# A change to a kernel

A Trainium2 kernel in raw Bass. Each change is traced through the code before it is run; then its result is given, and at the end why.

## The inputs

From the reference program:

~~~python
kernel_name = 'mk_macaron_d1_jaxref_r4_9f8d67'
~~~

The reference program's inputs, by name, type and shape:

~~~text
L0_attn_x: float32 [1, 4096, 256]
L0_attn_Wq: float32 [256, 256]
L0_attn_bq: float32 [256]
L0_attn_Wk: float32 [256, 256]
L0_attn_bk: float32 [256]
L0_attn_Wv: float32 [256, 256]
L0_attn_bv: float32 [256]
L0_attn_Wo: float32 [256, 256]
L0_attn_bo: float32 [256]
L0_ffn_router_weight: float32 [256, 8]
L0_ffn_gate_up_proj: float32 [8, 256, 512]
L0_ffn_gate_up_proj_bias: float32 [8, 512]
L0_ffn_down_proj: float32 [8, 256, 256]
L0_ffn_down_proj_bias: float32 [8, 256]
~~~

## The kernel

This version passes the check below. Parts that the changes do not touch are left out, as marked.

~~~python
from contextlib import ExitStack
import concourse.bass as bass
from concourse import mybir
ALU = mybir.AluOpType
ACT = mybir.ActivationFunctionType
AX = mybir.AxisListType
F32 = mybir.dt.float32
F32R = mybir.dt.float32r
BF16 = mybir.dt.bfloat16
I32 = mybir.dt.int32
U32 = mybir.dt.uint32
P = 128
T, H = 4096, 256
NT = T // P
NG = NT // 2
KC = H // P
E, I = 8, 256
# ... lines 18 to 22 left out
NS = T * TOPK // P + E
NP = NS // 2
FULL = T * TOPK // P + E - 1
RING = 4
QC = 8
QK = QC // 2
NQC = NQ // QC
PAD = 16
LIMIT, ALPHA = 7.0, 1.702
EPS = 1e-5
GLU_LIMIT = 6.9999536
MASKED = -3.0e38
SKIP = 16384.0
# ... lines 36 to 41 stand in the diff
C_P = C_SIN + NT * ROT
C_EPS = C_P + 2
C_E = C_EPS + 1
NCONST = C_E + E
NB = H
Q32, Q64 = 32, 64
# ... lines 48 to 53 stand in the diff
def repeat(eng, count, body):
    body(0)
    with eng.Fori(1, count) as it:
        body(it)
def stages(eng, step):
    for g in range(4):
        step(g, g, 0)
    with eng.Fori(1, NG // 4 - 1) as it:
        for j in range(4):
            step(it * 4 + j, j, it)
    for g in range(NG - 4, NG):
        step(g, g % 4, g // 4)
class Steps:
    def __init__(self, eng, sem, passed):
        self.eng, self.sem, self.passed, self.n, self.done_in_body = eng, sem, passed, 0, 0
    def hold(self):
        self.eng.sem_inc(self.passed, 1)
    def mark(self, ins):
        self.n = self.n + 1
        self.done_in_body += 1
        ins.then_inc(self.sem, 1)
        return self.n
    def need(self, n):
        self.eng.wait_ge(self.sem, n)
    def done(self, ins):
        self.need(self.mark(ins))
# ... lines 80 to 99 left out
def build(nc, x, Wq, bq, Wk, bk, Wv, bv, Wo, bo, Wr, Wup, bup, Wdn, bdn, consts, out):
# ... lines 101 to 103 left out
    def sem(name):
        return ctx.enter_context(nc.semaphore(name))
    def scratch(name, shape, dt=F32):
        return nc.dram_tensor(name, shape, dt).ap()
    with ctx:
# ... lines 109 to 121 left out
        xT = [sb(f"xT_{h}", [P, 2, 2, KC, P], F32R) for h in ("hi", "lo")]
# ... lines 123 to 133 left out
        slot_gate = sb("slot_gate", [P, RING, 2], F32)
# ... lines 135 to 141 left out
        work = sb("work", [P, WORK], F32)
        ps = ctx.enter_context(nc.psum_tensor("ps", [P, 8, 512], F32))
        ident = cst[:, C_ID:C_ID + P]
        def area(at, *shape, dt=F32):
# ... lines 146 to 148 left out
            words = n // 2 if dt is BF16 else n
            assert at + words <= WORK
            v = work[:, at:at + words]
            if dt is not F32:
# ... lines 153 to 170 left out
        xg = area(0, RING, 2, H + 1)
# ... lines 172 to 174 left out
        ysb = area(4616, RING, 2, H)
# ... lines 176 to 194 left out
        bstage = area(2304, NB)
        x_loaded = [sem(f"x_loaded{c}") for c in range(4)]
        consts_loaded = sem("consts_loaded")
        router_loaded = sem("router_loaded")
        out_w_loaded = sem("out_w_loaded")
        raw_loaded = [sem(f"raw_loaded{e}") for e in range(RAW)]
        xn_odd = sem("xn_odd")
        logits_made, logit_T_made, logits_turned_made = sem("logits_made"), sem("logit_T_made"), sem("logits_turned_made")
        raw_hi = sem("raw_hi")
        raw_lo = sem("raw_lo")
        folded = sem("folded")
        up_hi = sem("up_hi")
        qk_loaded, qk_folded, qk_hi, qk_lo = sem("qk_loaded"), sem("qk_folded"), sem("qk_hi"), sem("qk_lo")
# ... lines 208 to 214 stand in the diff
        pool_step = sem("pool_step")
        pool_passed = sem("pool_passed")
        dve_passed = sem("dve_passed")
        class Norm:
            def __init__(self, n):
                s = self.s = lambda name: sem(f"{name}{n}")
                self.var, self.sd, self.norm_in, self.xn = s("var"), s("sd"), s("norm_in"), s("xn")
                self.x_T, self.x_hi, self.x_lo = s("x_T"), s("x_hi"), s("x_lo")
        class Layer(Norm):
            def __init__(self, n):
                super().__init__(n)
                s = self.s
                self.xn_stored = [s(f"xn_stored_{j}") for j in range(2 if n else 4)]
# ... lines 228 to 232 left out
                self.hot_used, self.routed = s("hot_used"), s("routed")
                self.ones_in = s("ones_in")
                self.gathered = [s(f"gathered_{k}") for k in range(RING)]
                self.scattered = [s(f"scattered_{k}") for k in range(RING)]
                self.gu, self.glu, self.act = s("gu"), s("glu"), s("act")
                self.a_T, self.a_hi, self.a_lo = s("a_T"), s("a_hi"), s("a_lo")
                self.y_ps, self.y_sb = s("y_ps"), s("y_sb")
                self.y_loaded = [s(f"y_loaded_{j}") for j in range(4 if n else 2)]
                self.y_used = s("y_used")
        L = [Layer(0), Layer(1)]
        A = Norm(2)
        qk_ps, qk_sb, rot_parts, rot_done = sem("qk_ps"), sem("qk_sb"), sem("rot_parts"), sem("rot_done")
        rot_cos, g_used = sem("rot_cos"), sem("g_used")
        q_stored = [sem("q_stored_a"), sem("q_stored_b")]
        q_loaded = [sem(f"q_loaded_{j}") for j in range(4)]
        mid_pe, mid_dve, m_hi, m_lo = sem("mid_pe"), sem("mid_dve"), sem("m_hi"), sem("m_lo")
        q_T, q_hi, q_lo, o_ps, x_done = sem("q_T"), sem("q_hi"), sem("q_lo"), sem("o_ps"), sem("x_done")
        out_stored = sem("out_stored")
        block = ctx.enter_context(nc.Block())
        x_v = x.rearrange("b (p i) h -> p (b i) h", p=P)
        out_v = out.rearrange("b (p i) h -> p (b i) h", p=P)
        xn_v = [d.rearrange("(p i) h -> p i h", p=P) for d in xn_dram]
# ... lines 255 to 260 stand in the diff
                    area(w, 2, QK, NS * 2, dt=BF16).rearrange("p v k (j r) -> p v k j r", r=2))
        @block.sync
        def _(sp):
            sp.dma_start(cst[:, :], consts).then_inc(consts_loaded, 16)
            def load_x(c):
                sp.dma_start(xs[:, 8 * c:8 * c + 8, :], x_v[:, 8 * c:8 * c + 8, :]).then_inc(x_loaded[c], 16)
            sp.dma_start(up_bias[:, :], bup).then_inc(consts_loaded, 16)
            for c in range(4):
                load_x(c)
            def load_raw(e):
                if e >= RAW:
                    sp.wait_ge(raw_lo, e - RAW + 1)
# ... lines 273 to 279 stand in the diff
                             Wdn[e].rearrange("(c p) f -> p c f", p=P)).then_inc(loaded, 16)
            sp.wait_ge(bias_in, 1)
            sp.wait_ge(iotas_made, 1)
            def load_folded(dst, w, w_bias, loaded):
                sp.dma_start(dst[:, 1, :], w[P:2 * P, :]).then_inc(loaded, 16)
                sp.dma_start(dst[1:P, 0, :], w[1:P, :]).then_inc(loaded, 16)
                sp.dma_start(dst[0:1, 0, :], w_bias.rearrange("(a o) -> a o", a=1)).then_inc(loaded, 16)
            def store_xn(g):
                sp.wait_ge(L[0].xn, g + 1)
                sp.wait_ge(xn_odd, g + 1)
                sp.dma_start(pair(xn_v[0], g)[:, :, 0:H - 1], xn_f[g % 4][:, :, 1:H]).then_inc(L[0].xn_stored[g % 4], 16)
            stored = 0
            for e in range(E):
                while stored < STORES_AHEAD[e]:
                    store_xn(stored)
                    stored += 1
# ... lines 296 to 302 stand in the diff
            sp.dma_start(first_row[:, 1, 0:H], Wv[0:1, :].to_broadcast([P, H])).then_inc(qk_loaded, 16)
            def wait_scattered(n):
                for k in range(RING):
                    sp.wait_ge(L[n].scattered[k], 16 * sum(halves(s) for s in range(k, NP, RING)))
            wait_scattered(0)
            for b in range(2):
                sp.dma_start(ybuf[:, b], pair(y_v[0], b)).then_inc(L[0].y_loaded[b], 16)
            sp.wait_ge(qk_lo, 1)
            load_folded(wv, Wv, bv, out_w_loaded)
            sp.dma_start(wo, Wo.rearrange("(c p) o -> p c o", p=P)).then_inc(out_w_loaded, 16)
            with sp.Fori(0, NG // 2 - 1) as it:
                for b in range(2):
                    g = it * 2 + b
                    sp.wait_ge(L[0].y_used, g + 1)
                    sp.dma_start(ybuf[:, b], pair(y_v[0], g + 2)).then_inc(L[0].y_loaded[b], 16)
            for b in range(2):
                sp.wait_ge(q_stored[b], 16 * (NG // 2))
            sp.wait_ge(g_used, NG)
            for j in range(4):
                sp.dma_start(qin[:, j], pair(q_dram, j)).then_inc(q_loaded[j], 16)
            with sp.Fori(0, NG // 4 - 1) as it:
                for j in range(4):
                    g = it * 4 + j
                    sp.wait_ge(q_T, g + 1)
                    sp.dma_start(qin[:, j], pair(q_dram, g + 4)).then_inc(q_loaded[j], 16)
            wait_scattered(1)
            for j in range(4):
                sp.dma_start(ybuf[:, j], pair(y_v[1], j)).then_inc(L[1].y_loaded[j], 16)
            def finish(g, j, more):
                sp.wait_ge(L[1].y_used, g + 1)
                if more:
                    sp.dma_start(ybuf[:, j], pair(y_v[1], g + 4)).then_inc(L[1].y_loaded[j], 16)
                sp.dma_start(pair(out_v, g), pair(xs, g)).then_inc(out_stored, 16)
            with sp.Fori(0, NG // 4 - 1) as it:
                for j in range(4):
                    finish(it * 4 + j, j, True)
            for j in range(4):
                finish(NG - 4 + j, j, False)
            sp.wait_ge(out_stored, 16 * NG)
        @block.gpsimd
        def _(pool):
            st = Steps(pool, pool_step, pool_passed)
            st.done(nc.gpsimd.memset(wr[:, :, :], 0.0))
            pool.dma_start(wr[:, :, P - E:P], Wr.rearrange("(c p) e -> p c e", p=P)).then_inc(router_loaded, 16)
            numbers_v = numbers[:, :].rearrange("p (n k) -> p n k", k=2)
            def make_iotas():
                for k, (dst, n, pattern, base) in enumerate((
                        (iotaS, P, [[1, P], [0, 2]], 0),
                        (iotaJ, NS, [[1, NS], [0, 2]], 0),
# ... lines 352 to 358 stand in the diff
                for a in range(KC):
                    for f in range(0, dst.shape[-1], H):
                        ins = nc.gpsimd.tensor_tensor(dst[:, a, f:f + H], src[:, a, f:f + H],
                                                      hi[:, a, f:f + H].bitcast(F32), ALU.subtract)
                return ins
            for e in range(E):
                pool.wait_ge(up_hi, KC * (e + 1))
                low(up_w[1][:, :, e, :], raws[e % RAW][:, 0:KC * F].rearrange("p (c f) -> p c f", c=KC), up_w[0][:, :, e, :])
                pool.wait_ge(raw_hi, e + 1)
                low(dn_w[1][:, :, e, :], raws[e % RAW][:, KC * F:KC * (F + H)].rearrange("p (c f) -> p c f", c=KC),
                    dn_w[0][:, :, e, :]).then_inc(raw_lo, 1)
            def experts(n):
                l = L[n]
                for stored in l.xn_stored:
                    pool.wait_ge(stored, 16 * (NG // len(l.xn_stored)))
                pool.wait_ge(l.gates_stored, 16)
                pool.wait_ge(l.hot_used, NQC)
                nc.gpsimd.memset(xg[:, :, :, 0:1], 1.0).then_inc(l.ones_in, 1)
                pool.wait_ge(l.routed, 1)
                def gather(s):
                    k = s % RING
# ... lines 380 to 390 stand in the diff
                                                oob_is_err=False).then_inc(l.scattered[k], 16)
                for s in range(RING):
# ... lines 393 to 399 stand in the diff
                for s in range(NP - 2, NP):
                    scatter(s)
            experts(0)
            pool.wait_ge(qk_hi, 1)
            low(qk_w[1], qk_raw, qk_w[0]).then_inc(qk_lo, 1)
            def first_pass(g, j, it):
                if isinstance(g, int) and g >= NG - 2:
                    return
                v = qk[:, j % 2].rearrange("p u (h j c) -> p u h j c", j=HD // 2, c=2)
                pool.wait_ge(rot_cos, g + 1)
                pool.wait_ge(rot_parts, g + 1)
                r, i = v[:, :, :, 0:ROT, 0], v[:, :, :, 0:ROT, 1]
                nc.gpsimd.tensor_tensor(r, r, rotr, ALU.subtract)
# ... lines 413 to 421 left out
        def _(act):
            def high_up(e, c):
                act.wait_ge(folded, e + 1)
                nc.scalar.activation(up_w[0][:, c, e, :], raws[e % RAW][:, c * F:(c + 1) * F], ACT.Copy).then_inc(up_hi, 1)
            def high_down(e):
                nc.scalar.activation(dn_w[0][:, :, e, :],
                                     raws[e % RAW][:, KC * F:KC * (F + H)].rearrange("p (c f) -> p c f", c=KC),
                                     ACT.Copy).then_inc(raw_hi, 1)
# ... lines 430 to 451 left out
            def span_normalise(g):
# ... lines 453 to 455 left out
                wait(act, L[0].xn_stored[g % 4], 16 * (g // 4))
# ... lines 457 to 459 left out
            def xn_out(l, n, g, b):
                act.wait_ge(l.xn_T, g + 1)
                if n == 1:
                    act.dma_start(pair(xn_v[n], g)[:, :, 0:H - 1], xn_r[:, b, :, 1:H]).then_inc(l.xn_stored[b], 16)
                wait(act, logits_made, n * NG + g - 1)
                nc.scalar.activation(xTf[:, b], ps[:, b, :].rearrange("p (c u t) -> p c u t", u=2, c=KC),
                                     ACT.Copy).then_inc(l.xn_Tsb, 1)
            def logits_out(n):
                act.wait_ge(logits_made, n * NG + NG)
                nc.scalar.activation(logit_T, ps[:, 6, 0:2 * P].rearrange("p (u t) -> p u t", u=2),
                                     ACT.Copy).then_inc(logit_T_made, 1)
            def norm_step(l, n, g, b):
                if n == 1 and not (isinstance(g, int) and g == NG - 1):
                    sqrt_var(l, 1 - b, g + 1)
# ... lines 474 to 480 stand in the diff
            span_normalise(1)
            for g in range(NG):
                if g % 4 == 1 and g + 3 < NG:
                    span_sqrt(g // 4 + 1)
                if g + 2 < NG:
                    span_normalise(g + 2)
                norm_step(L[0], 0, g, g % 2)
                if g in WEIGHTS_AT:
                    high_parts(WEIGHTS_AT[g])
            logits_out(0)
            high_parts(6)
            def gates(n):
# ... lines 493 to 495 left out
                act.wait_ge(l.gated, 1)
                act.dma_start(xn_v[n][:, :, H - 1:H], first_gate[:, :, None],
                              allow_slow_non_contiguous=True).then_inc(l.gates_stored, 16)
                if n == 0:
                    high_parts(7)
                for ch in range(NQC):
                    act.wait_ge(l.hot_tile, ch + 1)
                    if ch >= 2:
                        act.wait_ge(l.hot_used, ch - 1)
                    _, ht, values = hot(ch % 2)
                    nc.scalar.activation(values[:, 1], ht, ACT.Copy, scale=cst[:, C_P:C_P + 1]).then_inc(l.hot_hi, 1)
                    if ch == 1:
# ... lines 508 to 515 stand in the diff
                def a_hi(s, b):
                    act.wait_ge(l.a_T, s + 1)
                    wait(act, l.y_ps, s - 1)
                    n = halves(s)
                    nc.scalar.activation(aTb[b][0][:, 0:n],
                                         ps[:, 6, :].rearrange("p (u c t) -> p u c t", u=2, c=KC)[:, 0:n], ACT.Copy).then_inc(l.a_hi, 1)
                def half_glu(s, b, u):
                    if u == 0:
                        wait(act, l.act, s - 1)
                    act.wait_ge(l.gu, s * 2 + u + 1)
                    nc.scalar.activation(glu[:, b, u, :],
                                         ps[:, 2 + 2 * b + u, :].rearrange("p (f c) -> p f c", c=2)[:, :, 0],
                                         ACT.Gelu_apprx_sigmoid).then_inc(l.glu, 1)
# ... lines 529 to 539 stand in the diff
                        x_hi(s + 1, 1 - b)
                    half_glu(s, b, 0)
                    if halves(s) == 2:
                        half_glu(s, b, 1)
# ... lines 544 to 550 stand in the diff
                def body(it):
                    for d in range(RING):
                        step(it * RING + 1 + d, d, it)
                body(0)
# ... lines 555 to 565 stand in the diff
            nc.scalar.activation(qk_w[0][:, :, :], qk_raw, ACT.Copy).then_inc(qk_hi, 1)
            def xT_high(g, b):
                act.wait_ge(A.x_T, g + 1)
                nc.scalar.activation(xT[0][:, b], ps[:, b, :].rearrange("p (u c t) -> p u c t", u=2, c=KC),
                                     ACT.Copy).then_inc(A.x_hi, 1)
            def qk_out(g, b, k):
                wait(act, q_stored[b], 16 * k)
                wait(act, g_used, g - 1)
                for u in range(2):
                    act.wait_ge(qk_ps, g * 2 + u + 1)
                    ins = nc.scalar.activation(qk[:, b, u, :], ps[:, 2 + 2 * b + u, :], ACT.Copy)
                ins.then_inc(qk_sb, 1)
            def scale_cos(g, b):
                act.wait_ge(qk_sb, g + 1)
                for u in range(2):
                    w = qk[:, b, u, :].rearrange("p (h j c) -> p h j c", j=HD // 2, c=2)
                    ins = nc.scalar.activation(w[:, :, 0, :], w[:, :, 0, :], ACT.Copy,
# ... lines 583 to 587 left out
            def first_pass(g, j, it):
                b, static = j % 2, isinstance(g, int)
                if not (static and g >= NG):
                    wait(act, g_used, g - 3)
# ... lines 592 to 606 left out
            def q_high(g, b):
                act.wait_ge(q_T, g + 1)
                nc.scalar.activation(xT[0][:, b], ps[:, 2 + b, :].rearrange("p (u c t) -> p u c t", u=2, c=KC),
                                     ACT.Copy).then_inc(q_hi, 1)
# ... lines 611 to 613 left out
            nc.scalar.activation(qk_w[0][:, :, 0:H], ps[:, 4, :].rearrange("p (a o) -> p a o", a=KC),
                                 ACT.Copy).then_inc(m_hi, 1)
            q_high(2, 0)
            sqrt_var(L[1], 0, 0)
            def second_pass(g, j, it):
                b = j % 2
                static = isinstance(g, int)
# ... lines 621 to 628 left out
        def _(pe):
            def transpose4(bank, src, n=2):
                for u in range(n):
                    for c in range(KC):
                        k = (u * KC + c) * P
                        ins = nc.tensor.transpose(ps[:, bank, k:k + P], src[:, u, c * P:(c + 1) * P], ident)
# ... lines 635 to 645 left out
            def xn_transpose(l, g):
                pe.wait_ge(l.xn, g + 1)
                src = xn_r[:, g % 2] if l is L[1] else xn_f[g % 4]
                for u in range(2):
                    if l is L[0] and u == 1:
                        pe.wait_ge(xn_odd, g + 1)
                    for c in range(KC):
                        k = (c * 2 + u) * P
                        ins = nc.tensor.transpose(ps[:, g % 2, k:k + P], src[:, u, c * P:(c + 1) * P], ident)
# ... lines 655 to 664 left out
            def logits_turned(n):
                pe.wait_ge(logit_T_made, n + 1)
                by_tile = ps[:, 4, 0:NT * E].rearrange("p (g u e) -> p u g e", u=2, e=E)
                for u in range(2):
                    ins = nc.tensor.transpose(by_tile[:, u], logit_T[:, u, :], ident)
# ... lines 670 to 677 left out
            def route(l):
# ... lines 679 to 684 left out
                for c in range(NQC):
# ... lines 686 to 694 left out
                    if c == 0:
                        pe.wait_ge(l.name_col, 1)
                        nc.tensor.matmul(ps[0:1, 5, 0:P], name_col[:, 0:1], ident, start=True,
                                         stop=True).then_inc(l.names_T, 1)
            def keep_running(count):
                for _ in range(count):
                    nc.tensor.transpose(ps[:, 4, 0:P], ident, ident)
            names = [[pe.alloc_register(f"expert_{k}{u}") for u in range(2)] for k in range(RING)]
            def experts(l):
                keep_running(50)
                pe.wait_ge(l.routed, 1)
                pe.wait_ge(raw_lo, E)
                pe.wait_ge(raw_hi, E)
                pe.wait_ge(l.ones_in, 1)
                def load_names(s, k):
                    pe.load(names[k], expert[0:1, bass.ds(s * 2, 2)])
# ... lines 711 to 721 stand in the diff
                                      up_w[1][:, c, bass.ds(e, 1), :], c == KC - 1, start=c == 0)
                    ins.then_inc(l.gu, 1)
                def a_transpose(s, b):
                    pe.wait_ge(l.act, s + 1)
                    wait(pe, l.a_lo, s)
# ... lines 727 to 735 stand in the diff
                                          dn_w[0][:, c, bass.ds(e[u], 1), :], dn_w[1][:, c, bass.ds(e[u], 1), :],
                                          c == KC - 1)
                    ins.then_inc(l.y_ps, 1)
                def step(s, d, it):
                    b, last = (1 + d) % 2, isinstance(s, int) and s + 1 >= NP
                    if not last:
                        x_transpose(s + 1, 1 - b, (d + 2) % RING, it + (d + 2) // RING)
                    e = named((d + 1) % RING)
                    up(s, b, 0, e[0])
                    if not last:
                        load_names(s + 1, (d + 2) % RING)
                    if halves(s) == 2:
                        up(s, b, 1, e[1])
                    a_transpose(s - 1, 1 - b)
                    if not (isinstance(s, int) and s < 2):
# ... lines 751 to 758 stand in the diff
                up(0, 0, 1, e[1])
                pe.wait_ge(bias_split, 1)
                def body(it):
# ... lines 762 to 772 stand in the diff
            def a_in(g, j):
                pe.wait_ge(A.xn, g + 1)
                transpose4(j % 2, xn_a[:, j]).then_inc(A.x_T, 1)
            def project(g, b):
                for u in range(2):
                    o = ps[:, 2 + 2 * b + u, :]
                    if u == 0:
                        pe.wait_ge(A.x_lo, g + 1)
                    for c in range(KC):
                        ins = product(o, xT[0][:, b, u, c, :], xT[1][:, b, u, c, :], qk_w[0][:, c, :], qk_w[1][:, c, :],
                                      c == KC - 1, start=c == 0)
                    ins.then_inc(qk_ps, 1)
            def key_sums(g, j, first=False, last=False):
# ... lines 786 to 792 left out
            def first_pass(g, j, it):
                static = isinstance(g, int)
# ... lines 795 to 798 left out
                if static and g == 0:
                    keep_running(12)
                if not (static and g < 3):
                    key_sums(g - 3, (j + 1) % 4, first=static and g == 3, last=static and g == NG + 2)
            keep_running(80)
# ... lines 804 to 824 left out
            def attend(g, b):
                for u in range(2):
                    o = ps[:, 4 + b, u * H:(u + 1) * H]
                    if u == 0:
                        wait(pe, x_done, g - 1)
# ... lines 830 to 832 left out
                    for a in range(KC):
                        ins = product(o, xT[0][:, b, u, a, :], xT[1][:, b, u, a, :], qk_w[0][:, a, 0:H],
# ... lines 835 to 841 left out
            def second_pass(g, j, it):
                b, static = j % 2, isinstance(g, int)
# ... lines 844 to 857 left out
        def _(dve):
# ... lines 859 to 865 left out
            def make_select():
                st.done(v.tensor_tensor(rows, ident[:, 0:E + 1], ident[:, Q32:Q32 + E + 1], ALU.add))
                st.done(v.tensor_tensor(rows, rows, ident[:, Q64:Q64 + E + 1], ALU.add))
                st.done(v.tensor_copy(select[:, :, :], rows[:, :, None].to_broadcast([P, E + 1, P])))
                st.done(v.tensor_scalar(not_first, cst[:, C_P:C_P + 1], 1.0, -1.0, ALU.min, ALU.mult))
            def split_biases():
                dve.wait_ge(bias_loaded, 16 * 6)
                st.done(v.tensor_copy(biases[:, :], bstage))
                st.done(v.tensor_tensor(bstage, bstage, biases[:, :], ALU.subtract))
                for q in (Q32, Q64):
                    st.done(v.tensor_copy(biases[q:q + 32, :], bstage[q:q + 32]))
                st.done(v.tensor_tensor(bstage[Q64:Q64 + 32], bstage[Q64:Q64 + 32], biases[Q64:Q64 + 32, :], ALU.subtract))
                v.tensor_copy(biases[Q64:Q64 + 32, :], bstage[Q64:Q64 + 32]).then_inc(bias_split, 1)
            def shift_up_bias():
# ... lines 880 to 886 stand in the diff
                v.tensor_tensor(w[:, 1, :], w[:, 1, :], row, ALU.subtract)
                return v.scalar_tensor_tensor(out=w[:, 0, :], in0=row, scalar=not_first, in1=w[:, 0, :],
                                              op0=ALU.mult, op1=ALU.add)
            mv = [[sbmv[:, 4 * b + 2 * u:4 * b + 2 * u + 2] for u in range(2)] for b in range(2)]
            def moment(b, c):
                return sbmv[:, 4 * b:4 * b + 4].rearrange("p (u c) -> p u c", c=2)[:, :, c]
            def moments(l, g, b):
                st.hold()
                for u in range(2):
                    ins = v.bn_stats(bst[:, b, u, :], xs[:, bass.ds(g * 2 + u, 1), :].rearrange("p a h -> p (a h)"))
                st.done(ins)
                st.hold()
                for u in range(2):
                    ins = v.bn_aggr(mv[b][u], bst[:, b, u, :])
                ins.then_inc(l.var, 1)
            def inverse(l, g, b):
                dve.wait_ge(l.sd, g + 1)
                return st.mark(v.reciprocal(small[:, 12 + 2 * b:14 + 2 * b], small[:, 8 + 2 * b:10 + 2 * b]))
            def normalise(l, dst, g, b, inverted):
                st.need(inverted)
                for u in range(2):
                    ins = v.tensor_scalar(dst[:, u, 0:H], xs[:, bass.ds(g * 2 + u, 1), :].rearrange("p a h -> p (a h)"),
                                          mv[b][u][:, 0:1], small[:, 12 + 2 * b + u:13 + 2 * b + u],
                                          ALU.subtract, ALU.mult)
                ins.then_inc(l.xn, 1)
            def scale_and_shift(l, g, b):
                wait(dve, l.xn, g - 1)
# ... lines 914 to 963 left out
            def span_normalise(g):
                c, t = g // 4, 2 * (g % 4) + 1
                dve.wait_ge(L[0].norm_in, c + 1)
                wait(dve, L[0].xn_T, g - 3)
                wait(dve, L[0].xn_stored[g % 4], 16 * (g // 4))
# ... lines 969 to 1003 left out
            def route(n):
# ... lines 1005 to 1018 left out
                v.tensor_tensor(small[:, 16:16 + NT], top[:, 1, :], top[:, 0, :], ALU.subtract).then_inc(l.gap, 1)
# ... lines 1020 to 1060 left out
                st.done(v.scalar_tensor_tensor(out=nam[:, 1, :], in0=ps[:, 3, NS:2 * NS], scalar=float(NQ // 2),
                                               in1=nam[:, 1, :], op0=ALU.mult, op1=ALU.add))
                st.done(v.tensor_scalar(nam[:, 0, :], nam[:, 1, :], 0.0, SKIP, ALU.is_equal, ALU.mult))
                v.scalar_tensor_tensor(out=sidx[:, :], in0=nam[:, 1, :], scalar=-1.0, in1=nam[:, 0, :],
                                       op0=ALU.add, op1=ALU.add)
                st.done(v.tensor_scalar(gidx[:, :], nam[:, 1, :], -1.0, 0.0, ALU.add, ALU.max))
                st.done(v.tensor_single_scalar(gidx[:, :], gidx[:, :], 1, ALU.logical_shift_right))
                dve.wait_ge(l.names, 1)
                v.engine_nop().then_inc(l.routed, 1)
                st.done(v.tensor_single_scalar(parity[:, :], sidx[:, :], 1, ALU.bitwise_and))
                st.done(v.tensor_copy(second[:, :], parity[:, :]))
                st.done(v.tensor_scalar(sign[:, :], second[:, :], -1.0, 0.5, ALU.mult, ALU.add))
                st.done(v.tensor_scalar(second[:, :], second[:, :], 0.5, None, ALU.mult))
# ... lines 1074 to 1086 stand in the diff
                def a_lo(s, b):
                    dve.wait_ge(l.a_hi, s + 1)
                    n = halves(s)
                    v.tensor_tensor(aTb[b][1][:, 0:n],
                                    ps[:, 6, :].rearrange("p (u c t) -> p u c t", u=2, c=KC)[:, 0:n],
                                    aTb[b][0][:, 0:n].bitcast(F32), ALU.subtract).then_inc(l.a_lo, 1)
                def clip(s, b, u):
                    if u == 0:
                        wait(dve, l.act, s)
                    dve.wait_ge(l.glu, s * 2 + u + 1)
                    return v.tensor_scalar(upv[:, u, :],
                                           ps[:, 2 + 2 * b + u, :].rearrange("p (f c) -> p f c", c=2)[:, :, 1],
                                           1.0 - LIMIT, 1.0 + LIMIT, ALU.max, ALU.min)
                def activate(s, b, between=None):
                    n = halves(s)
                    ins = clip(s, b, 0)
                    if between is not None:
                        between()
                    if n == 2:
                        ins = clip(s, b, 1)
# ... lines 1107 to 1113 stand in the diff
                    if not (isinstance(s, int) and s + 1 >= NP):
                        x_lo(s + 1, 1 - b, (d + 2) % RING)
                    activate(s, b)
                    a_lo(s - 1, 1 - b)
                def body(it):
                    for d in range(RING):
                        step(it * RING + 1 + d, d)
                st.loop((NP - 1) // RING, RING, body)
# ... lines 1122 to 1129 stand in the diff
                def add(c):
                    return v.tensor_tensor(pair(xs, g), pair(xs, g), ybuf[:, j, :, c, :], ALU.add)
                first = st.mark(add(0))
                if between is not None:
                    between()
                st.need(first)
                add(1).then_inc(l.y_used, 1)
            route(0)
            experts(L[0])
            def xT_low(g, b):
                dve.wait_ge(A.x_hi, g + 1)
                v.tensor_tensor(xT[1][:, b], ps[:, b, :].rearrange("p (u c t) -> p u c t", u=2, c=KC),
                                xT[0][:, b].bitcast(F32), ALU.subtract).then_inc(A.x_lo, 1)
            def rotate(g, b):
                dve.wait_ge(qk_sb, g + 1)
                wait(dve, rot_done, g)
# ... lines 1146 to 1150 left out
            def rotate_whole(g, b):
# ... lines 1152 to 1161 left out
                v.tensor_tensor(r, r, rotr, ALU.subtract)
                v.tensor_tensor(i, i, roti, ALU.add).then_inc(rot_done, 1)
            def first_pass(g, j, it):
                b, static = j % 2, isinstance(g, int)
# ... lines 1166 to 1186 left out
            def q_low(g, b):
                dve.wait_ge(q_hi, g + 1)
                v.tensor_tensor(xT[1][:, b], ps[:, 2 + b, :].rearrange("p (u c t) -> p u c t", u=2, c=KC),
                                xT[0][:, b].bitcast(F32), ALU.subtract).then_inc(q_lo, 1)
# ... lines 1191 to 1198 left out
            v.tensor_tensor(qk_w[1][:, :, 0:H], ps[:, 4, :].rearrange("p (a o) -> p a o", a=KC),
                            qk_w[0][:, :, 0:H].bitcast(F32), ALU.subtract).then_inc(m_lo, 1)
# ... lines 1201 to 1207 left out
            def second_pass(g, j, it):
                b, static = j % 2, isinstance(g, int)
# ... lines 1210 to 1213 left out
                wait(dve, l1.xn_stored[b], 16 * k)
# ... lines 1215 to 1264 left out
~~~

## The check

Each version is built for the chip and then run in the instruction-level simulator with its race detector on. The run must end, and the outputs must be finite and agree with the reference within bounds. A version can fail by a data race, a semaphore race, a deadlock, NaN or inf, wrong values, a read of memory that it has not written, or a refusal by the build. The simulator fills memory that was never written with NaN and refuses most reads of bytes that still belong to an earlier tile. The race detector takes semaphore waits and drains, with what follows from them, as order. Queue order serves between TensorE's matmuls and transposes, except in the row-tile case below; on another engine it does not order a compute instruction's write after an earlier compute instruction's read, whatever the distance. It also counts as data races, when nothing orders them, two engines on one PSUM bank and 32-partition quadrant, reads included; two matmuls from different row tiles of one tiling mode into one bank and quadrant; and two Pool instructions in which different Q7 cores both read or both write the same 16 partitions, the cores being counted from each operand's start partition. A wait on an engine's compute instruction covers its earlier compute instructions. Most reads of SBUF or PSUM bytes last written under another tensor's name are refused, padding included.

## Change 1, to the kernel above

~~~diff
--- before.py
+++ after.py
@@ -36,6 +36,7 @@
 WEIGHTS_AT = {3: 0, 6: 1, 9: 2, 11: 3, 13: 4, 15: 5}
 STORES_AHEAD = {0: 0, 1: 1, 2: 3, 3: 6, 4: 8, 5: 10, 6: 12, 7: 15}
 RAW = 3
+SPLIT = 16
 C_ID, C_UP, C_BLK = 0, P, 2 * P
 C_COS = 3 * P
 C_SIN = C_COS + NT
@@ -48,6 +49,10 @@
 WORK = 8192
 def halves(s):
     return min(2, FULL - 2 * s) if isinstance(s, int) else 2
+def turned(s):
+    return s + 2
+def evicted(s, u):
+    return s + 1 if isinstance(s, int) and s < NP - 3 else NP - 3 + 2 * (s - NP + 3) + u + 1
 def wait(eng, sem, n):
     if not (isinstance(n, int) and n <= 0):
         eng.wait_ge(sem, n)
@@ -208,7 +213,7 @@
         bias_in = sem("bias_in")
         bias_loaded = sem("bias_loaded")
         bias_split = sem("bias_split")
-        bias_zeroed = sem("bias_zeroed")
+        first_tile_in = sem("first_tile_in")
         consts_made = sem("consts_made")
         iotas_made = sem("iotas_made")
         dve_step = sem("dve_step")
@@ -255,6 +260,8 @@
         y_v = [d.rearrange("(p i k) h -> p i k h", p=P, k=TOPK) for d in y_dram]
         def pair(v, g):
             return v[:, bass.ds(g * 2, 2)]
+        def y_bank(s):
+            return {NP - 3: 0, NP - 1: 1}.get(s, 7) if isinstance(s, int) else 7
         def hot(b):
             h, j, w = ((0, 512, 800), (6208, 6720, 1376))[b]
             return (area(h, QK, P, 2, dt=BF16), area(j, QK, NS, 2, dt=BF16),
@@ -273,7 +280,8 @@
                 up = raws[e % RAW][:, 0:KC * F].rearrange("p (c f) -> p c f", c=KC)
                 loaded = raw_loaded[e % RAW]
                 sp.dma_start(up[:, 1, :], Wup[e, P:2 * P, :]).then_inc(loaded, 16)
-                sp.dma_start(up[1:P, 0, :], Wup[e, 1:P, :]).then_inc(loaded, 16)
+                sp.dma_start(up[SPLIT:P, 0, :], Wup[e, SPLIT:P, :]).then_inc(loaded, 16)
+                sp.dma_start(up[1:SPLIT, 0, :], Wup[e, 1:SPLIT, :]).then_inc(loaded, 16)
                 sp.dma_start(up[0:1, 0, :], up_bias[e:e + 1, :]).then_inc(loaded, 16)
                 sp.dma_start(first_rows[e % RAW], Wup[e, 0:1, :].to_broadcast([P, F])).then_inc(loaded, 16)
                 sp.dma_start(raws[e % RAW][:, KC * F:KC * (F + H)].rearrange("p (c f) -> p c f", c=KC),
@@ -296,7 +304,7 @@
                 load_raw(e)
             for g in range(stored, NG):
                 store_xn(g)
-            sp.wait_ge(L[0].routed, 1)
+            sp.wait_ge(L[0].x_T, turned(RING))
             for w, w_bias, c in ((Wq, bq, 0), (Wk, bk, H)):
                 load_folded(qk_raw[:, :, c:c + H], w, w_bias, qk_loaded)
                 sp.dma_start(first_row[:, 0, c:c + H], w[0:1, :].to_broadcast([P, H])).then_inc(qk_loaded, 16)
@@ -352,7 +360,7 @@
                         (numbers_v, NQ // 2, [[2, NQ // 2], [1, 2]], 1))):
                     st.done(nc.gpsimd.iota(iint[:, 0:n * 2], pattern=pattern, base=base, channel_multiplier=0))
                     st.done(nc.gpsimd.tensor_copy(dst[:, :, :], iint[:, 0:n * 2].rearrange("p (a b) -> p a b", b=2)))
-            nc.gpsimd.memset(bstage, 0.0).then_inc(bias_zeroed, 1)
+            st.mark(nc.gpsimd.memset(bstage, 0.0))
             make_iotas()
             pool.sem_inc(iotas_made, 1)
             def low(dst, src, hi):
@@ -380,11 +388,11 @@
                     for u in range(halves(s)):
                         pool.indirect_dma_start(xg[:, k, u, 1:H + 1], None, xn_dram[n],
                                                 bass.IndirectOffsetOnAxis(ap=gidx[:, 2 * s + u:2 * s + u + 1], axis=0)
-                                                ).then_inc(l.gathered[k], 16)
+                                                ).then_inc(first_tile_in if s == 0 and u == 0 else l.gathered[k], 16)
                 def scatter(s):
                     k = s % RING
-                    pool.wait_ge(l.y_sb, s + 1)
                     for u in range(halves(s)):
+                        pool.wait_ge(l.y_sb, evicted(s, u))
                         pool.indirect_dma_start(y_dram[n],
                                                 bass.IndirectOffsetOnAxis(ap=sidx[:, 2 * s + u:2 * s + u + 1], axis=0),
                                                 ysb[:, k, u, :], None, bounds_check=T * TOPK - 1,
@@ -393,7 +401,7 @@
                     gather(s)
                 for s in range(NP):
                     if s + RING < NP:
-                        pool.wait_ge(l.x_lo, s + 1)
+                        pool.wait_ge(l.x_lo, turned(s))
                         gather(s + RING)
                     if s >= 2:
                         scatter(s - 2)
@@ -474,7 +482,7 @@
                 xn_out(l, n, g, b)
             span_sqrt(0)
             span_normalise(0)
-            act.wait_ge(bias_zeroed, 1)
+            act.wait_ge(pool_step, 2)
             for q in (0, Q32, Q64):
                 act.dma_start(bstage[q:q + E, :], bdn).then_inc(bias_loaded, 16)
                 act.dma_start(bstage[q + E:q + E + 1, :], bo.rearrange("(a o) -> a o", a=1)).then_inc(bias_loaded, 16)
@@ -508,8 +516,13 @@
                         act.wait_ge(l.names_T, 1)
                         nc.scalar.activation(expert[:, :], ps[0:1, 5, 0:NS], ACT.Copy).then_inc(l.names, 1)
             def experts(l):
+                def x_hi_tile(b, u):
+                    act.wait_ge(l.x_T, u + 1)
+                    nc.scalar.activation(xT[0][:, b, u],
+                                         ps[:, 5 * u, 0:KC * P].rearrange("p (c t) -> p c t", c=KC),
+                                         ACT.Copy).then_inc(l.x_hi, 1)
                 def x_hi(s, b):
-                    act.wait_ge(l.x_T, s + 1)
+                    act.wait_ge(l.x_T, turned(s))
                     n = halves(s)
                     nc.scalar.activation(xT[0][:, b, 0:n],
                                          ps[:, b, :].rearrange("p (u c t) -> p u c t", u=2, c=KC)[:, 0:n], ACT.Copy).then_inc(l.x_hi, 1)
@@ -529,11 +542,13 @@
                 def y_out(s, k, rounds):
                     act.wait_ge(l.y_ps, s + 1)
                     wait(act, l.scattered[k], 32 * rounds)
-                    act.wait_ge(l.x_lo, s + 1)
+                    act.wait_ge(l.act, s + 1)
+                    late = isinstance(s, int) and s >= NP - 3
                     for u in range(halves(s)):
-                        ins = nc.scalar.activation(ysb[:, k, u, :], ps[:, 7, u * H:(u + 1) * H], ACT.Copy,
+                        ins = nc.scalar.activation(ysb[:, k, u, :], ps[:, y_bank(s), u * H:(u + 1) * H], ACT.Copy,
                                                    scale=slot_gate[:, k, u:u + 1])
-                    ins.then_inc(l.y_sb, 1)
+                        if late or u == 1:
+                            ins.then_inc(l.y_sb, 1)
                 def step(s, d, it):
                     b = (1 + d) % 2
                     if not (isinstance(s, int) and s + 1 >= NP):
@@ -544,7 +559,8 @@
                     a_hi(s - 1, 1 - b)
                     if not (isinstance(s, int) and s < 2):
                         y_out(s - 2, (d + 3) % RING, it - (d == 0))
-                x_hi(0, 0)
+                x_hi_tile(0, 0)
+                x_hi_tile(0, 1)
                 half_glu(0, 0, 0)
                 x_hi(1, 1)
                 half_glu(0, 0, 1)
@@ -555,11 +571,21 @@
                 body(1)
                 with act.Fori(2, (NP - 1) // RING) as it:
                     body(it)
-                for s in range((NP - 1) // RING * RING + 1, NP):
+                for s in range((NP - 1) // RING * RING + 1, NP - 2):
                     step(s, (s - 1) % RING, (s - 1) // RING)
-                y_out(NP - 2, (NP - 2) % RING, (NP - 2) // RING)
+                def y_last(s):
+                    y_out(s, s % RING, s // RING)
+                x_hi(NP - 1, 1)
+                half_glu(NP - 2, 0, 0)
+                a_hi(NP - 3, 1)
+                y_last(NP - 4)
+                half_glu(NP - 2, 0, 1)
+                y_last(NP - 3)
+                a_hi(NP - 2, 0)
+                half_glu(NP - 1, 1, 0)
+                y_last(NP - 2)
                 a_hi(NP - 1, 1)
-                y_out(NP - 1, (NP - 1) % RING, (NP - 1) // RING)
+                y_last(NP - 1)
             gates(0)
             experts(L[0])
             act.wait_ge(qk_folded, 1)
@@ -711,11 +737,21 @@
                 def named(k):
                     return [pe.snap(r, min_val=0, max_val=E - 1) for r in names[k]]
                 def x_transpose(s, b, k, rounds):
-                    pe.wait_ge(l.gathered[k], 32 * rounds + 16 * halves(s))
+                    pe.wait_ge(l.gathered[k], 32 * rounds + 16 * (1 if k == 0 else halves(s)))
                     transpose4(b, xg[:, k], halves(s)).then_inc(l.x_T, 1)
+                def x_transpose_tile(u):
+                    if u == 0:
+                        pe.wait_ge(first_tile_in, 16 * (2 if l is L[1] else 1))
+                    else:
+                        pe.wait_ge(l.gathered[0], 16)
+                    for c in range(KC):
+                        ins = nc.tensor.transpose(ps[:, 5 * u, c * P:(c + 1) * P], xg[:, 0, u, c * P:(c + 1) * P], ident)
+                    ins.then_inc(l.x_T, 1)
                 def up(s, b, u, e):
-                    if u == 0:
-                        pe.wait_ge(l.x_lo, s + 1)
+                    if isinstance(s, int) and s == 0:
+                        pe.wait_ge(l.x_lo, u + 1)
+                    elif u == 0:
+                        pe.wait_ge(l.x_lo, turned(s))
                     o = ps[:, 2 + 2 * b + u, :]
                     for c in range(KC):
                         ins = product(o, xT[0][:, b, u, c, :], xT[1][:, b, u, c, :], up_w[0][:, c, bass.ds(e, 1), :],
@@ -727,9 +763,10 @@
                     transpose4(6, act_v[:, b], halves(s)).then_inc(l.a_T, 1)
                 def down(s, b, e):
                     pe.wait_ge(l.a_lo, s + 1)
-                    wait(pe, l.y_sb, s)
+                    if y_bank(s) == 7:
+                        wait(pe, l.y_sb, min(s, NP - 3) if isinstance(s, int) else s)
                     for u in range(halves(s)):
-                        o = ps[:, 7, u * H:(u + 1) * H]
+                        o = ps[:, y_bank(s), u * H:(u + 1) * H]
                         bias(o, e[u])
                         for c in range(KC):
                             ins = product(o, aTb[b][0][:, u, c, :], aTb[b][1][:, u, c, :],
@@ -751,8 +788,9 @@
                         down(s - 2, b, named((d + 3) % RING))
                 load_names(0, 0)
                 load_names(1, 1)
-                x_transpose(0, 0, 0, 0)
-                keep_running(12)
+                x_transpose_tile(0)
+                keep_running(6)
+                x_transpose_tile(1)
                 e = named(0)
                 up(0, 0, 0, e[0])
                 x_transpose(1, 1, 1, 0)
@@ -762,11 +800,23 @@
                     for d in range(RING):
                         step(it * RING + 1 + d, d, it)
                 repeat(pe, (NP - 1) // RING, body)
-                for s in range((NP - 1) // RING * RING + 1, NP):
+                for s in range((NP - 1) // RING * RING + 1, NP - 2):
                     step(s, (s - 1) % RING, (s - 1) // RING)
-                down(NP - 2, 0, named((NP - 2) % RING))
+                def down_last(s):
+                    down(s, s % 2, named(s % RING))
+                x_transpose(NP - 1, 1, (NP - 1) % RING, (NP - 1) // RING)
+                e = named((NP - 2) % RING)
+                up(NP - 2, 0, 0, e[0])
+                load_names(NP - 1, (NP - 1) % RING)
+                a_transpose(NP - 3, 1)
+                down_last(NP - 4)
+                up(NP - 2, 0, 1, e[1])
+                down_last(NP - 3)
+                a_transpose(NP - 2, 0)
+                up(NP - 1, 1, 0, named((NP - 1) % RING)[0])
+                down_last(NP - 2)
                 a_transpose(NP - 1, 1)
-                down(NP - 1, 1, named((NP - 1) % RING))
+                down_last(NP - 1)
             layer_norm_loop(L[0])
             route(L[0])
             experts(L[0])
@@ -880,7 +930,7 @@
                 odd = up_bias[:, :].rearrange("e (f c) -> e f c", c=2)[:, :, 1]
                 v.tensor_scalar(odd, odd, 1.0, None, ALU.add).then_inc(bias_in, 1)
             def fold(e):
-                dve.wait_ge(raw_loaded[e % RAW], 80 * (e // RAW + 1))
+                dve.wait_ge(raw_loaded[e % RAW], 96 * (e // RAW + 1))
                 fold_rows(raws[e % RAW][:, 0:KC * F].rearrange("p (c f) -> p c f", c=KC),
                           first_rows[e % RAW]).then_inc(folded, 1)
             def fold_rows(w, row):
@@ -1074,13 +1124,19 @@
                 if n == 0:
                     split_biases()
             def experts(l):
-                def x_lo(s, b, k):
-                    dve.wait_ge(l.x_hi, s + 1)
-                    n = halves(s)
-                    for u in range(n):
+                def gates_in(s, k):
+                    for u in range(halves(s)):
                         v.scalar_tensor_tensor(out=slot_gate[:, k, u:u + 1], in0=xg[:, k, u, H:H + 1],
                                                scalar=sign[:, bass.ds(s * 2 + u, 1)],
                                                in1=second[:, bass.ds(s * 2 + u, 1)], op0=ALU.mult, op1=ALU.add)
+                def x_lo_tile(b, u):
+                    dve.wait_ge(l.x_hi, u + 1)
+                    v.tensor_tensor(xT[1][:, b, u], ps[:, 5 * u, 0:KC * P].rearrange("p (c t) -> p c t", c=KC),
+                                    xT[0][:, b, u].bitcast(F32), ALU.subtract).then_inc(l.x_lo, 1)
+                def x_lo(s, b, k):
+                    dve.wait_ge(l.x_hi, turned(s))
+                    n = halves(s)
+                    gates_in(s, k)
                     v.tensor_tensor(xT[1][:, b, 0:n],
                                     ps[:, b, :].rearrange("p (u c t) -> p u c t", u=2, c=KC)[:, 0:n],
                                     xT[0][:, b, 0:n].bitcast(F32), ALU.subtract).then_inc(l.x_lo, 1)
@@ -1107,7 +1163,10 @@
                     st.done(ins)
                     v.scalar_tensor_tensor(out=act_v[:, b, 0:n], in0=glu[:, b, 0:n], scalar=GLU_LIMIT,
                                            in1=upv[:, 0:n, :], op0=ALU.min, op1=ALU.mult).then_inc(l.act, 1)
-                x_lo(0, 0, 0)
+                x_lo_tile(0, 0)
+                dve.wait_ge(l.x_hi, 2)
+                gates_in(0, 0)
+                x_lo_tile(0, 1)
                 activate(0, 0, lambda: x_lo(1, 1, 1))
                 def step(s, d):
                     b = (1 + d) % 2
@@ -1122,8 +1181,12 @@
                 if l is L[0]:
                     dve.wait_ge(qk_loaded, 16 * 9)
                     fold_rows(qk_raw, first_row[:, 0, :]).then_inc(qk_folded, 1)
-                for s in range((NP - 1) // RING * RING + 1, NP):
+                for s in range((NP - 1) // RING * RING + 1, NP - 2):
                     step(s, (s - 1) % RING)
+                x_lo(NP - 1, 1, (NP - 1) % RING)
+                activate(NP - 2, 0, lambda: a_lo(NP - 3, 1))
+                a_lo(NP - 2, 0)
+                activate(NP - 1, 1)
                 a_lo(NP - 1, 1)
             def combine(l, g, j, k, between=None):
                 dve.wait_ge(l.y_loaded[j], 16 * (k + 1))
~~~

### Trace

1. Hunks in order.
 - `SPLIT`, `turned` and `evicted` are new helpers.
 - `bias_zeroed` goes and `first_tile_in` comes, so the semaphore count is equal.
 - `y_bank`: down output in PSUM bank 0 for s=NP-3, bank 1 for NP-1, else 7.
 - The raw up load is cut at partition 16.
 - SP waits `x_T` instead of `routed` before loading `qk_raw`.
 - The `bstage` memset is marked on `pool_step`, and ACT waits for 2.
 - Gather 0/0 signals `first_tile_in`, and scatter waits per half.
 - ACT: tile-wise x_hi, `y_out` waits `act`, new tail.
 - PE: tile-wise first transpose in banks 0 and 5, new tail.
 - DVE: 96 for 80, `gates_in` split off, `x_lo_tile`, new tail.

2. Constants. `ybuf[:, j, :, c, :]` is used with c of 0 and 1, and `ps[0:1, 5, 0:P]` must hold NS names, so TOPK is 2. Then NS=72, NP=36, FULL=71, and halves(35)=1. The loops cover s=1..32. The old remainder was 33, 34, 35; the new one is range(33, 34), with 34 and 35 written out.

3. Raw load. The DMAs on `loaded` are up[:,1], up[16:128], up[1:16], row 0, first_rows and down: six, giving 96. `fold` waits 96*(e//3+1), the full total. The next load into the slot waits `raw_lo` e-2, which follows the fold. Partitions 0, 1..15 and 16..127 are all covered.

4. Bias memset. Does `pool_step >= 2` mean `bstage` is zero? `st.done(memset(wr))` gives 1 and is waited for. Between it and the `bstage` memset the printed code has a DMA, a view and a def. The memset is therefore increment 2 and the first iota increment 3. The Trainium skill says an instruction completes only when all eight cores are done (GPSIMD page) and that the GpSimd queue is strict FIFO (PSUM page), so 2 belongs to the memset. `n` rises with the mark, so the next `done` waits 3. `Steps.loop` is not printed; Pool's later pass waits on `rot_cos` from ACT, well after this ACT wait.

5. Counts of x_T, x_hi and x_lo. The two tiles of s=0 give 1 and 2; s=1 gives 3, s=35 gives 37. `turned(s)=s+2` fits. `up(0,..,u)` waits u+1. Pool waits `turned(s)` before gather(s+4). For s=0 that is 2, raised by `x_lo_tile(0, 1)`, which follows `gates_in(0, 0)`, so the gate column and both halves have been read before slot 0 is refilled.

6. Gather semaphores. `gathered[0]` gets 16 in round 0 and 32 in each later round: total 16+32*rounds, and the wait is `32 * rounds + 16 * 1`. For s=4 it is 48, for s=32 it is 272. k=3, s=35 waits 256+16, matching eight full rounds and one half. `first_tile_in` is 16 in layer 0 and 32 in layer 1; each is the whole amount issued by then. `gates_in(0, 0)` needs both gathers: x_hi>=2 follows x_T>=2, which follows both waits.

7. Bank 5 at the start. Can tile 1's transpose meet an earlier reader? ACT reads names from bank 5 and raises `names`; DVE waits it and raises `routed`; PE waits `routed`. Next writer: up(1,1,1), after x_lo>=3, which covers the DVE read and, through x_hi, ACT's. Bank 0 is rewritten by x_transpose(2), after up(0,0,1) waited x_lo>=2. ACT on bank 5 beside DVE on bank 0 is two banks. `keep_running(6)` stays in bank 4.
 The shapes agree: both sides are [P, KC, P], fp32 in PSUM, with one PSUM input on DVE.

8. `y_out` waits act instead of x_lo. Who orders `slot_gate`? DVE runs x_lo(s) in step s-1, before activate(s), so act>=s+1 covers it; for s=0 the gates precede `activate(0, 0, ...)`. For the overwrite, gates of s follow x_hi(s), which ACT issues after y_out(s-4). In the tail, x_hi(35) follows y_out(31) of step 33. Closed.

9. Eviction counts. s=0..32 raise `y_sb` once each, at u==1: 33. s=33 gives 34 and 35, s=34 gives 36 and 37, s=35 gives 38. `evicted(33,0)`=33+0+0+1=34, `evicted(34,1)`=37, `evicted(35,0)`=38. A middle one, s=10, gives 11. Runtime s in ACT only reaches y_out(30), and those increment once.

10. Banks for down. down(32) waits y_sb 32, so 31 is out of bank 7. down(33) goes to bank 0, last read by x_lo(34); up(34) waited x_lo 36 first. down(34) in bank 7 waits min(34,33)=33, so 32 is out. down(35) goes to bank 1, after up(35) waited x_lo 37. y_out uses the same `y_bank`. After layer 0, bank 0 is next written by `a_in` behind `A.xn`, which depends on `y_loaded`, all scatters and all y_sb increments. `keep_running(80)` uses bank 4, whose readers finished before act 36, waited by a_transpose(35).

11. Does the tail block? Order by dependencies:
 - PE transposes 35; ACT x_hi(35); DVE x_lo(35). up(34,0) leads to glu 69 and clip.
 - a_transpose(33) needs act 34 and a_lo 33, both from DVE step 33. a_hi(33) needs y_ps 32, from down(31) in step 33.
 - down(32), y_out(32) with scattered[0]>=256 (eight pairs, s=0..28); up(34,1), glu 70.
 - DVE runs a_lo(33) between the clips, so down(33) gets a_lo 34; y_out(33) waits act 34.
 - act 35, then a_transpose(34), a_hi(34), a_lo(34).
 - up(35), glu 71, act 36. down(34) needs a_lo 35 and y_sb 33. y_out(34) waits act 35.
 - a_transpose(35), a_hi(35), a_lo(35), down(35), y_out(35) follow.
 No cycle.

12. Buffer reuse in the tail. up(34) writes banks 2 and 3: act 33 was waited by a_transpose(32). up(35) writes bank 4: a_transpose(33) waited act 34. Bank 6: each a_transpose(s) waits a_lo s. act_v[0] by activate(34) follows a_lo(32); act_v[1] by activate(35) follows a_lo(33). aTb[1] by a_hi(35) waits y_ps 34, so down(33) came after a_hi(33)'s data; aTb[0] by a_hi(34) waits y_ps 33, down(32). glu is guarded by act s-1.

13. Registers. load_names(35, 3) comes after down(31), the last user of names[3]. down 32, 33, 34, 35 use 0, 1, 2, 3. Parities s%2 match the b arguments. Index 70..71 lies inside NS.

14. SP wait. x_T>=6 comes with x_transpose(4), in PE step 3, which needs nothing from the q/k load. PE waited `routed` before it, so the old ordering is kept. DVE asks for qk_loaded only after its loop.

15. Weighing. No fault was found. The riskiest access is down(33) and down(35) into banks 0 and 1, closed by `pe.wait_ge(l.x_lo, turned(s))` in up(34) and up(35). The remaining doubt is the unprinted bodies. The version is expected to pass.

Verdict before the run: it passes the check (chance of passing: 90 in 100).

### Result

The version passed the check. It also gave the right result on a Trainium2 chip.

## Why change 1 passed

A near version failed with a data race:

~~~text
RaceCondition: Single-core race (core 0)
WRITE(work) without proper synchronization with prior op WRITE(work) which is Pool instruction #7, but this WRITE is only synchronized with Pool instructions through #5. The current op is SDMA packets on HWDGE queue of Activation (qActDynamicHW) engines 0,1,2,3,4,5,6,7 (#0 on engine 0).
Prior Instruction I-388 :  PL Memset out=[dt.float32@work_set+2304:[[8192, 128], [1, 256]]] mode=Const constant=0  update:S[pool_step]++1
[cut]
~~~

From that version to this one:

~~~diff
--- before.py
+++ after.py
@@ -483,5 +483,5 @@
             span_sqrt(0)
             span_normalise(0)
-            act.wait_ge(pool_step, 1)
+            act.wait_ge(pool_step, 2)
             for q in (0, Q32, Q64):
                 act.dma_start(bstage[q:q + E, :], bdn).then_inc(bias_loaded, 16)
~~~

The easiest place to break is the new bias wait. The change deletes `bias_zeroed`, which only the `bstage` memset raised, and puts the memset on the shared counter with `st.mark(nc.gpsimd.memset(bstage, 0.0))`. ACT's wait on that counter must therefore reach that memset's number. `st.done(nc.gpsimd.memset(wr[:, :, :], 0.0))` makes `pool_step` 1, the `bstage` memset makes it 2, and the first iota makes it 3. `act.wait_ge(pool_step, 2)` thus waits for the zeros before the `bdn` and `bo` rows are sent into the same bytes.

The near version waits for 1, which the `wr` memset already meets. Its message names exactly this pair: the `Memset` at `work_set+2304`, Pool instruction #7 with `update:S[pool_step]++1`, and a write by the Activation queue's DMA. That DMA is ordered only behind Pool #5, so zeros could land over loaded bias rows. The counts come from the code. The rule that a write must be ordered behind an earlier write comes from the check and the message.

The other large risk, the tail's `down` into banks 0 and 1, is closed by `pe.wait_ge(l.x_lo, turned(s))` in `up`: 36 for pair 34 and 37 for pair 35.

The trace in hindsight. The forecast was right. Step 4 decided the point that the near version breaks: `wr` is increment 1, `bstage` 2, the first iota 3. Recounting confirms 96 on the raw load, 48 and 272 on `gathered[0]`, 33 to 38 on `y_sb`, 256 on `scattered[0]`, and `x_T` 6 for the SP wait. Step 15 ranked banks 0 and 1 as riskiest; that access holds too, though the shown failure belongs to step 4. Step 4 noted that `Steps.loop` is not printed, and steps 7, 10 and 15 touch bodies that are partly left out. The simulator pass settles those doubts for the check, and the reported chip run gave the right result.

To carry over. When a dedicated semaphore is replaced by a wait on a shared step counter, number every increment on that counter from the start. Check that the awaited value is the one raised by the instruction whose write must be finished, or by a later compute instruction of the same engine, not by an earlier one.
